# A change to a kernel

A Trainium2 kernel in Tile. Each change is traced through the code before it is run; then its result is given, and at the end why.

## The inputs

From the reference program:

~~~python
kernel_name = 'mk_prb_d1_jaxref_r4_309c20'
def setup_inputs(seed: int=0):
    np.random.seed(seed)
    _w = jnp.asarray
    def _L0_attn_setup():
        import jax, jax.numpy as jnp
        import numpy as np
        B, T, C = (8, 256, 512)
        def wkv(time_decay, time_first, k, v):
            w = -jnp.exp(time_decay)
            u = time_first
            b, t, c = k.shape
            k_t = jnp.transpose(k, (1, 0, 2))
            v_t = jnp.transpose(v, (1, 0, 2))
            def step(carry, kv):
                p, q, o = carry
                kt, vt = kv
                no = jnp.maximum(o, u + kt)
                A = jnp.exp(o - no)
                Bc = jnp.exp(u + kt - no)
                y = (A * p + Bc * vt) / (A * q + Bc)
                no2 = jnp.maximum(w + o, kt)
                A2 = jnp.exp(w + o - no2)
                B2 = jnp.exp(kt - no2)
                return ((A2 * p + B2 * vt, A2 * q + B2, no2), y)
            init = (jnp.zeros((b, c), k.dtype), jnp.zeros((b, c), k.dtype), jnp.full((b, c), -1e+38, k.dtype))
            _, y = jax.lax.scan(step, init, (k_t, v_t))
            return jnp.transpose(y, (1, 0, 2))
        key = jax.random.key(seed)
        k1, k2, k3, k4, k5 = jax.random.split(key, 5)
        x = jax.random.normal(k1, (B, T, C), dtype=jnp.float32)
        W_rvk = jax.random.normal(k2, (3 * C, C), dtype=jnp.float32) / np.sqrt(C).astype(np.float32)
        W_out = jax.random.normal(k3, (C, C), dtype=jnp.float32) / np.sqrt(C).astype(np.float32)
        time_decay = jax.random.normal(k4, (C,), dtype=jnp.float32) * 0.1
        time_first = jax.random.normal(k5, (C,), dtype=jnp.float32) * 0.1
        return {'x': x, 'W_rvk': W_rvk, 'W_out': W_out, 'time_decay': time_decay, 'time_first': time_first}
    _L0_attn_in = _L0_attn_setup()
    def _L0_ffn_setup():
        import jax, jax.numpy as jnp
        import numpy as np
        B, S, H = (2, 512, 512)
        INTER = 256
        N_ROUTED = 8
        ZERO = 4
        TOTAL = N_ROUTED + ZERO
        TOP_K = 2
        SCALE = 1.5
        key = jax.random.key(seed)
        k0, k1, k2, k3, k4, k5 = jax.random.split(key, 6)
        w = 0.02
        return {'hidden_states': jax.random.normal(k0, (B, S, H), jnp.float32), 'classifier_w': jax.random.normal(k1, (TOTAL, H), jnp.float32) * w, 'e_score_correction_bias': jax.random.normal(k2, (TOTAL,), jnp.float32) * w, 'gate_w': jax.random.normal(k3, (N_ROUTED, INTER, H), jnp.float32) * w, 'up_w': jax.random.normal(k4, (N_ROUTED, INTER, H), jnp.float32) * w, 'down_w': jax.random.normal(k5, (N_ROUTED, H, INTER), jnp.float32) * w}
    _L0_ffn_in = _L0_ffn_setup()
    _d = {'L0_attn_x': _L0_attn_in['x'], 'L0_attn_W_rvk': _L0_attn_in['W_rvk'], 'L0_attn_W_out': _L0_attn_in['W_out'], 'L0_attn_time_decay': _L0_attn_in['time_decay'], 'L0_attn_time_first': _L0_attn_in['time_first'], 'L0_ffn_classifier_w': _L0_ffn_in['classifier_w'], 'L0_ffn_e_score_correction_bias': _L0_ffn_in['e_score_correction_bias'], 'L0_ffn_gate_w': _L0_ffn_in['gate_w'], 'L0_ffn_up_w': _L0_ffn_in['up_w'], 'L0_ffn_down_w': _L0_ffn_in['down_w']}
    _x0 = _d['L0_attn_x']
    _d['L0_attn_x'] = jax.random.normal(jax.random.fold_in(jax.random.key(seed), 1), (1, 2048, 512), dtype=_x0.dtype)
    del _x0
    return _d
~~~

## The kernel

This version passes the check below. Parts that the changes do not touch are left out, as marked.

~~~python
from contextlib import ExitStack
import numpy as np
import concourse.bass as bass
import concourse.tile as tile
from concourse import mybir
from concourse._compat import with_exitstack
from concourse.masks import make_identity, make_upper_triangular
F32 = mybir.dt.float32
BF16 = mybir.dt.bfloat16
I32 = mybir.dt.int32
U16 = mybir.dt.uint16
AF = mybir.ActivationFunctionType
ALU = mybir.AluOpType
AX = mybir.AxisListType
SP = mybir.EngineType.SP
P = 128
T = 2048
C = 512
CC = C // P
TB = 512
NTB = T // TB
NJ = TB // P
NT = T // P
E = 8
ET = 12
INTER = 256
IC = INTER // P
SCALE = 1.5
EPS = 1e-5
LOW = -3.0e38
O_INIT = -1.0e38
MIXED = 2
GROUP = 32
TILES = 23
MIXED_AT = (3, 7)
MAX_TILES = 40
FAR = 8192.0
NV = 5
QW = 32
@with_exitstack
def layer(ctx: ExitStack, tc: tile.TileContext, x, w_rvk, w_out, decay, first, cls, ebias, gu, down, out):
    nc = tc.nc
    def pool(name, bufs, **kw):
        return ctx.enter_context(tc.tile_pool(name=name, bufs=bufs, **kw))
    const = pool("const", 1)
    keep = pool("keep", 1)
    xyp = pool("xy", 5)
    ewp = pool("ew", 3)
    gathered = pool("gathered", 2)
    wk1 = pool("wk1", 1)
    rows = pool("rows", 3)
    basep = pool("base", 4)
    rp = pool("route", 1)
    small = pool("small", 2)
    kvp = pool("kv", 5)
    erp = pool("er", 4)
    wk = pool("wk", 2)
    ex_p = pool("exp", 2)
    dram = pool("dram", 1, space=bass.MemoryType.DRAM)
    ps_mm = pool("ps_mm", 2, space=bass.MemoryType.PSUM)
    ps_gu = pool("ps_gu", 2, space=bass.MemoryType.PSUM)
    ps_o = pool("ps_o", 2, space=bass.MemoryType.PSUM)
    ps_tr = pool("ps_tr", 2, space=bass.MemoryType.PSUM)
    xs = dram.tile([T, C], F32, tag="xs", name="xs")
    xt = {}
    def load_x(b):
        if b < 3:
            t = ewp.tile([P, NJ, C], F32, tag="gw", name=f"x{b}")
        else:
            t = xyp.tile([P, NJ, C], F32, tag="xy", name=f"x{b}")
        for j in range(NJ):
            i = b * NJ + j
            nc.sync.dma_start(t[:, j, :], x[i * P : (i + 1) * P, :])
            xt[i] = t[:, j, :]
    wrvk_sb = {}
    def load_w(n):
        wrvk_sb[n] = keep.tile([P, CC, C], F32, tag=f"wrvk{n}", name=f"wrvk{n}")
        nc.sync.dma_start(wrvk_sb[n], w_rvk[n])
    load_x(0)
    load_w(2)
    cls_sb = const.tile([P, CC, QW], F32, tag="cls", name="cls_sb")
# ... lines 82 to 87 left out
    bias_sb = const.tile([P, ET], F32, tag="bias", name="bias_sb")
    nc.sync.dma_start(bias_sb, ebias.partition_broadcast(P))
    wdec = const.tile([P, CC], F32, tag="wdec", name="wdec")
    nc.sync.dma_start(wdec, decay)
    first_sb = const.tile([P, CC], F32, tag="first", name="first_sb")
    nc.sync.dma_start(first_sb, first)
    wout_sb = keep.tile([P, CC, C], F32, tag="wout", name="wout_sb")
    nc.sync.dma_start(wout_sb, w_out)
    def store_xn(b):
        for j in range(NJ):
            i = b * NJ + j
            nc.sync.dma_start(xs[i * P : (i + 1) * P, :], xt[i])
    ones = const.tile([P, P], BF16, tag="ones", name="ones")
    nc.vector.memset(ones, 1.0)
    blank = basep.tile([P, C], F32, tag="base", name="blank")
    nc.gpsimd.memset(blank, 0.0)
    def begin_output():
        nc.gpsimd.tensor_copy(spare[:, 1:2], mx[:, 0:1])
        for b in range(NTB):
            bs = slice(b * TB, (b + 1) * TB)
            nc.gpsimd.dma_start(out[bs, :], x[bs, :])
        nc.gpsimd.dma_start(out[T:, :], blank)
    ident = const.tile([P, P], F32, tag="ident", name="ident")
    make_identity(nc, ident)
    eps_sb = const.tile([P, 2], F32, tag="eps", name="eps_sb")
    nc.gpsimd.memset(eps_sb[:, 0:1], EPS)
    quarters = const.tile([P, ET], F32, tag="quarters", name="quarters")
    nc.gpsimd.tensor_add(quarters, ident[:, 0:ET], ident[:, QW : QW + ET])
    for q in range(2, CC):
        nc.gpsimd.tensor_add(quarters, quarters, ident[:, q * QW : q * QW + ET])
    before = const.tile([P, P], BF16, tag="before", name="before")
    make_upper_triangular(nc, before, 1.0, diag=False)
    rank = const.tile([P, ET], F32, tag="rank", name="rank")
    for n in range(ET):
        nc.gpsimd.memset(rank[:, n : n + 1], float(ET - n))
    def iota(shape, pattern, cm, tag, dt, base=0):
        i32 = rp.tile([P, *shape], I32, tag=f"{tag}_i", name=f"{tag}_i")
        nc.gpsimd.iota(i32, pattern=pattern, base=base, channel_multiplier=cm)
        t = const.tile([P, *shape], dt, tag=tag, name=tag)
        nc.gpsimd.tensor_copy(t, i32)
        return t
    lane = iota([P], [[1, P]], 0, "lane", BF16)
    tiles128 = iota([MAX_TILES], [[P, MAX_TILES]], 0, "tiles128", BF16)
    tiles_f = iota([MAX_TILES], [[P, MAX_TILES]], 0, "tiles_f", F32)
    number = iota([MIXED], [[1, MIXED]], 0, "number", F32, 1)
    expert = iota([E], [[1, E]], 0, "expert", F32)
    tok_j = iota([2, NT], [[0, 2], [1, NT]], 0, "tok_j", BF16, 1)
    tok_p = iota([1], [[0, 1]], 1, "tok_p", F32)
    spare = iota([2], [[0, 2]], 1, "spare", F32, T + P)
    vals = rp.tile([P, 2, NT, NV], BF16, tag="vals", name="vals")
    nc.gpsimd.tensor_copy(vals[:, :, :, 0], tok_j)
    nc.gpsimd.tensor_copy(vals[:, :, :, 1], tok_p.unsqueeze(1).to_broadcast([P, 2, NT]))
    one8 = rp.tile([P, E], F32, tag="one8", name="one8")
    nc.gpsimd.memset(one8, 1.0)
    hotb = rp.tile([P, NT + 1, E], BF16, tag="hotb", name="hotb")
    nc.gpsimd.memset(hotb[:, NT, :], 0.0)
    state = []
    for c in range(CC):
        s = const.tile([P, 5], F32, tag=f"state{c}", name=f"state{c}")
        nc.gpsimd.memset(s, 0.0)
        nc.gpsimd.memset(s[:, 0:1], O_INIT)
        state.append(s)
    nc.scalar.activation(eps_sb[:, 1:2], eps_sb[:, 0:1], AF.Sqrt)
    mv = const.tile([P, NT, 2], F32, tag="mv", name="mv")
    rstd = const.tile([P, NT], F32, tag="rstd", name="rstd")
    shift = const.tile([P, NT], F32, tag="shift", name="shift")
    xnT = {}
    pl = ps_o.tile([P, NT, ET], F32, tag="o", name="pl")
    def norm(b):
        js = slice(b * NJ, (b + 1) * NJ)
        for j in range(NJ):
            i = b * NJ + j
            st = small.tile([P, 6], F32, tag="st", name=f"st{i}")
            nc.vector.bn_stats(st, xt[i])
            nc.vector.bn_aggr(mv[:, i, :], st)
        var = mv[:, js, 1]
        ve = small.tile([P, NJ], F32, tag="ve", name=f"ve{b}")
        nc.vector.tensor_scalar_add(ve, var, EPS)
        sd = small.tile([P, NJ], F32, tag="sd", name=f"sd{b}")
        nc.scalar.activation(sd, var, AF.Sqrt, bias=eps_sb[:, 0:1])
        r0 = small.tile([P, NJ], F32, tag="r0", name=f"r0{b}")
        nc.vector.reciprocal(r0, sd)
        sq = small.tile([P, NJ], F32, tag="sq", name=f"sq{b}")
        nc.vector.tensor_mul(sq, r0, r0)
        nc.vector.tensor_mul(sq, sq, ve)
        nc.vector.tensor_scalar(sq, sq, -0.5, 1.5, ALU.mult, ALU.add)
        nc.vector.tensor_mul(rstd[:, js], r0, sq)
        nc.vector.scalar_tensor_tensor(shift[:, js], mv[:, js, 0], -1.0, rstd[:, js], ALU.mult, ALU.mult)
        for j in range(NJ):
            i = b * NJ + j
            t, r = xt[i], rstd[:, i : i + 1]
            if j % 2 == 0:
                nc.vector.tensor_scalar(t, t, mv[:, i, 0:1], r, ALU.subtract, ALU.mult)
            else:
                nc.scalar.activation(t, t, AF.Identity, bias=shift[:, i : i + 1], scale=r)
        store_xn(b)
    def turn_block(b):
        xnT[b] = xyp.tile([P, CC, TB], F32, tag="xy", name=f"xnT{b}")
        for c in range(CC):
            if c % 2 == 0:
                pt = ps_tr.tile([P, TB], F32, tag="tr", name=f"pt{b}_{c}")
            else:
                pt = ps_gu.tile([P, TB], F32, tag="gu", name=f"pt{b}_{c}")
            for j in range(NJ):
                nc.tensor.transpose(pt[:, j * P : (j + 1) * P], xt[b * NJ + j][:, c * P : (c + 1) * P], ident)
            nc.scalar.copy(xnT[b][:, c, :], pt)
    lgs = {}
    def logits(b):
        lg = ps_tr.tile([P, TB], F32, tag="tr", name=f"lg{b}")
        for c in range(CC):
            nc.tensor.matmul(
                lg[c * QW : (c + 1) * QW, :],
                cls_sb[:, c, :],
                xnT[b][:, c, :],
                start=True,
                stop=True,
                tile_position=(0, c * QW),
            )
        lgs[b] = rows.tile([P, TB], F32, tag="rb", name=f"lgs{b}")
        nc.scalar.copy(lgs[b], lg)
    def add_quarters(b):
        for j in range(NJ):
            nc.tensor.matmul(
                pl[:, b * NJ + j, :], lgs[b][:, j * P : (j + 1) * P], quarters, start=True, stop=True
            )
    yT, kvr = {}, {}
    def project(b, c, parts=(("k", 2), ("v", 1), ("r", 0))):
        n = f"{b}_{c}"
        for name, m in parts:
            ps = ps_mm.tile([P, TB], F32, tag="mm", name=f"p{name}{n}")
            for k in range(CC):
                nc.tensor.matmul(
                    ps,
                    wrvk_sb[m][:, k, c * P : (c + 1) * P],
                    xnT[b][:, k, :],
                    start=(k == 0),
                    stop=(k == CC - 1),
                )
                if k < CC - 1:
                    yield
            t = (erp if name == "r" else kvp).tile([P, TB], F32, tag=name, name=f"{name}{n}")
            if name == "r":
                nc.scalar.activation(t, ps, AF.Exp, scale=-1.0)
            else:
                nc.scalar.copy(t, ps)
            kvr[b, c, name] = t
            yield
    def scan(b, c):
        n = f"{b}_{c}"
        s = state[c]
        w, cf = wdec[:, c : c + 1], cfac[:, c : c + 1]
        k = kvr[b, c, "k"]
        if c == 0:
            yT[b] = xyp.tile([P, CC, TB], F32, tag="xy", name=f"yT{b}")
        obv = wk.tile([P, 3, TB + 1], F32, tag="obv", name=f"obv{n}")
        nc.vector.tensor_copy(obv[:, :, 0:1], s[:, 0:3].unsqueeze(2))
        o, bs, bvs = (obv[:, m, 0:TB] for m in range(3))
        o2, b2, bv = (obv[:, m, 1 : TB + 1] for m in range(3))
        nc.vector.tensor_tensor_scan(o2, w.to_broadcast([P, TB]), k, s[:, 0:1], ALU.add, ALU.max)
        a2 = wk.tile([P, TB], F32, tag="a2", name=f"a2{n}")
        nc.vector.scalar_tensor_tensor(a2, o, w, o2, ALU.add, ALU.subtract)
        nc.vector.tensor_sub(b2, k, o2)
        yield
        nc.scalar.activation(a2, a2, AF.Exp)
        nc.scalar.activation(b2, b2, AF.Exp)
        yield
        v = kvr[b, c, "v"]
        sums = wk1.tile([P, 2, TB], F32, tag="sums", name=f"sums{n}")
        sq, sp = sums[:, 0, :], sums[:, 1, :]
        nc.vector.tensor_tensor_scan(sq, bs, a2, s[:, 3:4], ALU.add, ALU.mult)
        nc.vector.tensor_mul(bv, b2, v)
        nc.vector.tensor_tensor_scan(sp, bvs, a2, s[:, 4:5], ALU.add, ALU.mult)
        er = kvr[b, c, "r"]
        den = wk1.tile([P, TB], F32, tag="den", name=f"den{n}")
        nc.vector.scalar_tensor_tensor(den, b2, cf, sq, ALU.mult, ALU.add)
        nc.vector.scalar_tensor_tensor(den, er, 1.0, den, ALU.add, ALU.mult)
        num = wk.tile([P, TB], F32, tag="a2", name=f"num{n}")
        nc.vector.scalar_tensor_tensor(num, bv, cf, sp, ALU.mult, ALU.add)
        yield
        if b + 1 < NTB:
            nc.gpsimd.tensor_copy(s[:, 0:3].unsqueeze(2), obv[:, :, TB : TB + 1])
            nc.scalar.copy(s[:, 3:5].unsqueeze(2), sums[:, :, TB - 1 : TB])
        nc.vector.reciprocal(den, den)
        nc.vector.tensor_mul(yT[b][:, c, :], num, den)
        yield
    units = [(b, c) for b in range(NTB) for c in range(CC)]
    LEAD = 4
    def whole(gen):
        for _ in gen:
            pass
    def all_products():
        for name, m in (("k", 2), ("v", 1), ("r", 0)):
            for u in range(2):
                yield from project(*units[u], ((name, m),))
        for u in range(2, len(units)):
            yield from project(*units[u])
    products = all_products()
    def fill(n):
        for _ in range(n):
            next(products, None)
    manual = ExitStack()
    manual.enter_context(tc.manual_schedule())
    warm = ps_mm.tile([P, TB], F32, tag="mm", name="warm")
    for _ in range(26):
        nc.tensor.matmul(
            warm, ones, ones.unsqueeze(1).to_broadcast([P, TB // P, P]), start=True, stop=True
        )
    norm(0)
    turn_block(0)
    for b in range(NTB):
        if b + 1 < NTB:
            norm(b + 1)
        fill(1 if b else 2)
        logits(b)
        fill(1 if b else 3)
        if b + 1 < NTB:
            turn_block(b + 1)
        add_quarters(b)
    def wide(tag, n=1):
        shape = [P, NT, ET] if n == 1 else [P, n, NT, ET]
        return rp.tile(shape, F32, tag=tag, name=tag)
    def narrow(tag):
        return rp.tile([P, NT], F32, tag=tag, name=tag)
    def per_expert(a):
        return a.unsqueeze(2).to_broadcast([P, NT, ET])
    def per_tile(a, n=ET):
        return a.unsqueeze(1).to_broadcast([P, NT, n])
    mx = narrow("mx")
    nc.vector.tensor_reduce(mx, pl, AX.X, ALU.max)
    probs = wide("probs")
    nc.vector.tensor_tensor(probs, pl, per_expert(mx), ALU.subtract)
    nc.scalar.activation(probs, probs, AF.Exp)
    nc.scalar.activation(wdec, wdec, AF.Exp)
    begin_output()
    sm = narrow("sm")
# ... lines 323 to 328 left out
    def best(n):
        top = narrow("top")
        nc.vector.tensor_reduce(top, biased, AX.X, ALU.max)
        h = hot[:, n]
        nc.vector.tensor_tensor(h, biased, per_expert(top), ALU.is_equal)
        nc.vector.tensor_tensor(h, h, per_tile(rank), ALU.mult)
        at = narrow("at")
        nc.vector.tensor_reduce(at, h, AX.X, ALU.max)
        nc.vector.tensor_tensor(h, h, per_expert(at), ALU.is_equal)
# ... lines 338 to 340 left out
    nc.vector.tensor_add(hotb[:, :NT, :], hot[:, 0, :, :E], hot[:, 1, :, :E])
    fill(9)
    pc = ps_o.tile([P, NT + 1, E], F32, tag="o", name="pc")
    nc.tensor.matmul(
        pc, ones, hotb[:, NT, :].unsqueeze(1).to_broadcast([P, NT + 1, E]), start=True, stop=False
    )
    for j in range(NT):
        nc.tensor.matmul(
            pc[:, j + 1 :, :],
            ones,
            hotb[:, j, :].unsqueeze(1).to_broadcast([P, NT - j, E]),
            start=False,
            stop=False,
        )
    nc.tensor.matmul(pc, before, hotb, start=False, stop=True)
    hot8 = rp.tile([P, 2, NT, E], F32, tag="hot8", name="hot8")
    nc.vector.tensor_copy(hot8, hot[:, :, :, :E])
    real = rp.tile([P, 2, NT], F32, tag="real", name="real")
    nc.vector.tensor_reduce(real, hot8, AX.X, ALU.add)
    far = rp.tile([P, 2, NT], F32, tag="far", name="far")
    nc.vector.tensor_scalar(far, real, -FAR, FAR, ALU.mult, ALU.add)
    nc.vector.tensor_tensor(hot, hot, probs.unsqueeze(1).to_broadcast([P, 2, NT, ET]), ALU.mult)
    wts = rp.tile([P, 2, NT], F32, tag="wts", name="wts")
    nc.vector.tensor_reduce(wts, hot[:, :, :, :E], AX.X, ALU.add)
    nc.vector.tensor_scalar_mul(wts, wts, 0.5 * SCALE)
    for n in range(3):
        nc.vector.tensor_copy(vals[:, :, :, 2 + n], wts)
        if n < 2:
            nc.vector.tensor_sub(wts, wts, vals[:, :, :, 2 + n])
    def narrow8(tag, dt=F32):
        return rp.tile([P, E], dt, tag=tag, name=tag)
    up_i = narrow8("up_i", I32)
    nc.vector.tensor_scalar(up_i, pc[:, NT, :], GROUP - 1.0, 0.0, ALU.add, ALU.max)
    split_i = const.tile([P, 2, E], I32, tag="split_i", name="split_i")
    nc.vector.tensor_single_scalar(split_i[:, 0, :], up_i, 2 * T - P, ALU.bitwise_and)
    nc.vector.tensor_single_scalar(split_i[:, 1, :], up_i, P - GROUP, ALU.bitwise_and)
    split = rp.tile([P, 2, E], F32, tag="split", name="split")
# ... lines 378 to 381 left out
    turns = rp.tile([P, 2, E], F32, tag="turns", name="turns")
    taken = rp.tile([P, 2, E], F32, tag="taken", name="taken")
# ... lines 384 to 396 left out
    pos = rp.tile([P, NT, E], F32, tag="pos", name="pos")
    nc.vector.tensor_tensor(pos, pc[:, :NT, :], per_tile(base, E), ALU.add)
    there = rp.tile([P, 2, E], F32, tag="there", name="there")
# ... lines 400 to 410 left out
    moved = rp.tile([P, NT, E], F32, tag="moved", name="moved")
# ... lines 412 to 414 left out
    picked = rp.tile([P, 2, NT, E], F32, tag="picked", name="picked")
# ... lines 416 to 418 left out
    slot = rp.tile([P, 2, NT], F32, tag="slot", name="slot")
    nc.vector.tensor_reduce(slot, picked, AX.X, ALU.add)
    slot_i = const.tile([P, 2, NT], I32, tag="slot_i", name="slot_i")
    nc.vector.tensor_copy(slot_i, slot)
    low_i = rp.tile([P, 2, NT], I32, tag="low_i", name="low_i")
    nc.vector.tensor_single_scalar(low_i, slot_i, P - 1, ALU.bitwise_and)
    low = rp.tile([P, 2, NT], BF16, tag="low", name="low")
    nc.vector.tensor_copy(low, low_i)
    high_b = rp.tile([P, 2, NT], BF16, tag="high_b", name="high_b")
    nc.vector.tensor_sub(far, far, low)
    nc.vector.tensor_add(high_b, far, slot)
    def place_tiles():
        later = rp.tile([P, MAX_TILES, E - 1], F32, tag="later", name="later")
        nc.vector.tensor_tensor(
            later,
            tiles_f.unsqueeze(2).to_broadcast([P, MAX_TILES, E - 1]),
            ends[:, : E - 1].unsqueeze(1).to_broadcast([P, MAX_TILES, E - 1]),
            ALU.is_ge,
        )
        which = rp.tile([P, MAX_TILES + 1], F32, tag="which", name="which")
        nc.vector.tensor_reduce(which[:, :MAX_TILES], later, AX.X, ALU.add)
        nc.vector.tensor_scalar_mul(which[:, MAX_TILES:], ends[:, E - 1 :], 1.0 / P)
        which_i = const.tile([P, MAX_TILES + 1], I32, tag="which_i", name="which_i")
        nc.vector.tensor_copy(which_i, which)
        return which_i
    NK = 2 * NT
    lowhot = xyp.tile([P, NK, P], BF16, tag="xy", name="lowhot")
    pi = ps_o.tile([P, NV, MAX_TILES], F32, tag="o", name="pi")
    fill(18)
    for m in range(2):
        ks = slice(m * NT, (m + 1) * NT)
        nc.vector.tensor_tensor(
            lowhot[:, ks, :],
            lane.unsqueeze(1).to_broadcast([P, NT, P]),
            low[:, m].unsqueeze(2).to_broadcast([P, NT, P]),
            ALU.is_equal,
        )
        hh = rp.tile([P, NT, MAX_TILES], BF16, tag="hh", name=f"hh{m}")
        nc.vector.tensor_tensor(
            hh,
            tiles128.unsqueeze(1).to_broadcast([P, NT, MAX_TILES]),
            high_b[:, m].unsqueeze(2).to_broadcast([P, NT, MAX_TILES]),
            ALU.is_equal,
        )
        tok = ewp.tile([P, NT, NV, MAX_TILES], BF16, tag="gw", name=f"tok{m}")
        nc.vector.tensor_tensor(
            tok,
            hh.unsqueeze(2).to_broadcast([P, NT, NV, MAX_TILES]),
            vals[:, m].unsqueeze(3).to_broadcast([P, NT, NV, MAX_TILES]),
            ALU.mult,
        )
        for j in range(NT):
            k = m * NT + j
            nc.tensor.matmul(pi, lowhot[:, k, :], tok[:, j], start=(k == 0), stop=(k == NK - 1))
        if m == 0:
            which_i = place_tiles()
            fill(7)
    nc.vector.tensor_scalar_mul(wdec, wdec, -1.0)
    cfac = const.tile([P, CC], F32, tag="cfac", name="cfac")
    nc.vector.tensor_add(cfac, first_sb, wdec)
    nc.scalar.activation(cfac, cfac, AF.Exp)
    zero = rp.tile([P, 2, NT], F32, tag="zero", name="zero")
    nc.vector.tensor_reduce(zero, hot[:, :, :, E:], AX.X, ALU.add)
    zw = const.tile([P, NT], F32, tag="zw", name="zw")
    nc.vector.tensor_add(zw, zero[:, 0], zero[:, 1])
    nc.vector.tensor_scalar_mul(zw, zw, SCALE)
    pis = rp.tile([P, NV, MAX_TILES], F32, tag="pis", name="pis")
    nc.vector.tensor_copy(pis, pi)
    token = rp.tile([P, MAX_TILES], F32, tag="token", name="token")
    nc.vector.scalar_tensor_tensor(token, pis[:, 0], float(P), pis[:, 1], ALU.mult, ALU.add)
    token_i = const.tile([P, MAX_TILES], I32, tag="token_i", name="token_i")
    nc.vector.tensor_scalar(token_i, token, -float(P), 0.0, ALU.add, ALU.max)
    empty = rp.tile([P, MAX_TILES], F32, tag="empty", name="empty")
    nc.vector.tensor_scalar(empty, token, float(P), spare[:, 0:1], ALU.is_lt, ALU.mult)
    to_i = const.tile([P, MAX_TILES], I32, tag="to_i", name="to_i")
    nc.vector.scalar_tensor_tensor(to_i, token, -float(P), empty, ALU.add, ALU.add)
    wplace = const.tile([P, MAX_TILES], F32, tag="wplace", name="wplace")
    nc.vector.tensor_add(wplace, pis[:, 3], pis[:, 4])
    nc.vector.tensor_add(wplace, wplace, pis[:, 2])
    late = rp.tile([P, 1 + MIXED], F32, tag="late", name="late")
    nc.vector.tensor_single_scalar(late[:, 0:1], tok_p, float(P - GROUP), ALU.is_ge)
    nc.vector.tensor_add(late[:, 1:], token[:, :MIXED], empty[:, :MIXED])
    nc.vector.tensor_scalar(late[:, 1:], late[:, 1:], spare[:, 0:1], late[:, 0:1], ALU.subtract, ALU.mult)
    late_i = const.tile([P, MIXED], I32, tag="late_i", name="late_i")
    nc.vector.tensor_scalar(late_i, late[:, 1:], spare[:, 0:1], -float(P), ALU.add, ALU.add)
    turn8 = rp.tile([P, 2, E], F32, tag="turn8", name="turn8")
    nc.vector.tensor_mul(turn8, turns, taken)
    owns = rp.tile([P, MIXED, 2, E], F32, tag="owns", name="owns")
# ... lines 507 to 515 left out
    owner = rp.tile([P, MIXED, 2], F32, tag="owner", name="owner")
    nc.vector.tensor_reduce(owner, owns, AX.X, ALU.add)
    owner_i = const.tile([P, MIXED, 2], I32, tag="owner_i", name="owner_i")
# ... lines 519 to 521 left out
    for m, at in enumerate(MIXED_AT):
        seq.insert(at, m)
    def column(i):
        return seq[i] if i < TILES else 0
    def is_mixed(i):
        return i < TILES and seq[i] < MIXED
    parts = [(i, h) for i in range(TILES) for h in range(1 + is_mixed(i))]
    ahead = [sum(p[0] < i for p in parts) for i in range(TILES + 1)]
    def gather(i, token=token_i):
        xg = gathered.tile([P, C], F32, tag="xg", name=f"xg{i}")
        nc.gpsimd.indirect_dma_start(
            out=xg,
            out_offset=None,
            in_=xs,
            in_offset=bass.IndirectOffsetOnAxis(ap=token[:, column(i) : column(i) + 1], axis=0),
        )
        st.setdefault(i, {"w": [], "e": [], "d": []})["xg"] = xg
    def fetch(i, h=0, which=None):
# ... lines 540 to 549 left out
        w = ewp.tile([P, CC, 2 * INTER], F32, tag="gw", name=f"gw{i}_{h}")
# ... lines 551 to 554 left out
    def fetch_down(i, h=0):
        d = ewp.tile([P, IC, C], F32, tag="dw", name=f"dw{i}_{h}")
        nc.sync.dma_start(d, down[bass.ds(st[i]["e"][h], 1)].rearrange("o p c n -> p (o c) n"))
        st[i]["d"].append(d)
    fetched = {"w": 0, "d": 0}
    def fetch_parts(what, i):
        while fetched[what] < min(ahead[i] + 3, len(parts)):
            (fetch if what == "w" else fetch_down)(*parts[fetched[what]])
            fetched[what] += 1
    def product(i, out_, lhs, rhs, c, last):
        if not is_mixed(i):
            nc.tensor.matmul(out_, lhs[:, c, :], rhs[0][:, c, :], start=(c == 0), stop=(c == last))
# ... lines 567 to 577 left out
    def turn(i):
        pt = ps_tr.tile([P, CC, P], F32, tag="tr", name=f"px{i}")
        for c in range(CC):
            nc.tensor.transpose(pt[:, c, :], st[i]["xg"][:, c * P : (c + 1) * P], ident)
        xgT = wk1.tile([P, CC, P], F32, tag="xgT", name=f"xgT{i}")
        nc.scalar.copy(xgT, pt)
        st[i]["xgT"] = xgT
    def flip(i):
        xp = wk1.tile([P, 2, C], U16, tag="xp", name=f"xp{i}")
        nc.scalar.copy(xp, st[i]["xg"].bitcast(U16).rearrange("p (c h) -> p h c", h=2))
        xq = ex_p.tile([P, 2 * CC, P], U16, tag="xq", name=f"xq{i}")
        nc.sync.dma_start_transpose(xq, xp.rearrange("p h c -> p (h c)"))
        st[i]["xq"] = xq
    def unite(i):
        xgT = wk1.tile([P, CC, P], F32, tag="xgT", name=f"xgT{i}")
        nc.scalar.copy(
            xgT.bitcast(U16).rearrange("p c (t h) -> p c t h", h=2),
            st[i]["xq"].rearrange("p (h c) t -> p c t h", h=2),
        )
        st[i]["xgT"] = xgT
    def up(i, cs):
        if 0 in cs:
            st[i]["pg"] = ps_gu.tile([P, 2, INTER], F32, tag="gu", name=f"pg{i}")
        pg = st[i]["pg"]
        for c in cs:
            product(i, pg, st[i]["xgT"], st[i]["w"], c, CC - 1)
    def activate(i):
        pg = st[i]["pg"]
        th = wk1.tile([P, INTER], F32, tag="th", name=f"th{i}")
        nc.scalar.activation(th, pg[:, 0, :], AF.Tanh, scale=0.5)
        nc.vector.scalar_tensor_tensor(th, th, 1.0, pg[:, 0, :], ALU.add, ALU.mult)
        act = ex_p.tile([P, INTER], F32, tag="act", name=f"act{i}")
        nc.vector.tensor_mul(act, th, pg[:, 1, :])
        st[i]["act"] = act
    def turn_act(i):
        pt = ps_tr.tile([P, IC, P], F32, tag="tr", name=f"pa{i}")
        for c in range(IC):
            nc.tensor.transpose(pt[:, c, :], st[i]["act"][:, c * P : (c + 1) * P], ident)
        actT = wk1.tile([P, IC, P], F32, tag="ap", name=f"actT{i}")
        nc.scalar.copy(actT, pt)
        st[i]["actT"] = actT
    def flip_act(i):
        ap = wk1.tile([P, 2, INTER], U16, tag="ap", name=f"ap{i}")
        nc.scalar.copy(ap, st[i]["act"].bitcast(U16).rearrange("p (c h) -> p h c", h=2))
        aq = wk1.tile([P, 2 * IC, P], U16, tag="aq", name=f"aq{i}")
        nc.sync.dma_start_transpose(aq, ap.rearrange("p h c -> p (h c)"))
        st[i]["aq"] = aq
    def unite_act(i):
        actT = wk1.tile([P, IC, P], F32, tag="actT", name=f"actT{i}")
        nc.scalar.copy(
            actT.bitcast(U16).rearrange("p c (t h) -> p c t h", h=2),
            st[i]["aq"].rearrange("p (h c) t -> p c t h", h=2),
        )
        st[i]["actT"] = actT
    def finish(i, weight=wplace, to=to_i):
        po = ps_o.tile([P, C], F32, tag="o", name=f"po{i}")
        for c in range(IC):
            product(i, po, st[i]["actT"], st[i]["d"], c, IC - 1)
        yo = rows.tile([P, C], F32, tag="rb", name=f"yo{i}")
        nc.scalar.activation(yo, po, AF.Identity, scale=weight[:, column(i) : column(i) + 1])
        k = column(i)
        def scatter(ps, index):
            nc.gpsimd.indirect_dma_start(
                out=out,
                out_offset=bass.IndirectOffsetOnAxis(ap=index, axis=0),
                in_=yo[ps],
                in_offset=None,
                compute_op=ALU.add,
            )
# ... lines 647 to 652 left out
    held = []
    def scatter_held():
        while held:
            held.pop()()
# ... lines 657 to 670 left out
    def second_half(i, n):
        if i + 1 < n:
            unite(i + 1)
        if i + 2 < n:
            flip(i + 2)
        if i > 1:
            finish(i - 2)
        if i == n - 1:
            finish(i - 1)
        if i > 0:
            fetch_parts("d", i - 1)
    xrows, orows = {}, {}
    def read_xn(b, js=range(NJ)):
        if b >= NTB - 2:
            t = ewp.tile([P, NJ, C], F32, tag="gw", name=f"xrows{b}")
        for j in js:
            i = b * NJ + j
            if b >= NTB - 2:
                xrows[i] = t[:, j, :]
            else:
                xrows[i] = basep.tile([P, C], F32, tag="base", name=f"xrow{i}")
            nc.sync.dma_start(xrows[i], xs[i * P : (i + 1) * P, :])
    def read_out(b):
        t = xyp.tile([P, NJ, C], F32, tag="xy", name=f"orows{b}")
        for j in range(NJ):
            i = b * NJ + j
            orows[i] = t[:, j, :]
            nc.sync.dma_start(orows[i], out[i * P : (i + 1) * P, :])
            nc.vector.scalar_tensor_tensor(
                orows[i], xrows[i], zw[:, i : i + 1], orows[i], ALU.mult, ALU.add
            )
    def attention(b, js=range(NJ)):
        for j in js:
            i = b * NJ + j
            if i < (NTB - 2) * NJ - 2:
                po = ps_tr.tile([P, C], F32, tag="tr", name=f"pw{i}")
            elif j >= 2 if i in orows else j % 2 == 1:
                po = ps_mm.tile([P, C], F32, tag="mm", name=f"pw{i}")
            else:
                po = ps_o.tile([P, C], F32, tag="o", name=f"pw{i}")
            if i == NT - 1:
                for h, ph in enumerate((po, ps_tr.tile([P, C // 2], F32, tag="tr", name="pw_last"))):
                    hs = slice(h * C // 2, (h + 1) * C // 2)
                    for c in range(CC):
                        nc.tensor.matmul(
                            ph[:, : C // 2],
                            yT[b][:, c, j * P : (j + 1) * P],
                            wout_sb[:, c, hs],
                            start=(c == 0),
                            stop=(c == CC - 1),
                        )
                        yield
                    nc.vector.tensor_add(orows[i][:, hs], orows[i][:, hs], ph[:, : C // 2])
                    nc.sync.dma_start(out[i * P : (i + 1) * P, hs], orows[i][:, hs])
                continue
            for c in range(CC):
                nc.tensor.matmul(
                    po,
                    yT[b][:, c, j * P : (j + 1) * P],
                    wout_sb[:, c, :],
                    start=(c == 0),
                    stop=(c == CC - 1),
                )
                yield
            if i in orows:
                nc.vector.tensor_add(orows[i], orows[i], po)
                nc.sync.dma_start(out[i * P : (i + 1) * P, :], orows[i])
            else:
                nc.vector.scalar_tensor_tensor(
                    xrows[i], xrows[i], zw[:, i : i + 1], po, ALU.mult, ALU.add
                )
                nc.gpsimd.dma_start(out[i * P : (i + 1) * P, :], xrows[i], accum_op=ALU.add)
    gather(0)
    gather(1)
    for i in range(2):
        fetch(i)
        fetch_down(i)
        fetched["w"] += 1
        fetched["d"] += 1
    fill(2)
    stages = [scan(*u) for u in units]
    next(stages[0])
    fill(3)
    next(stages[0])
    fill(4)
    next(stages[0])
    flip(0)
    flip(1)
    fill(5)
    next(stages[0])
    gather(2)
    unite(0)
    UNIT = 19.0
    after = {12: (0, 0), 13: (0, 1), 18: (0, 2), 19: (0, 3), 32: (1, 0), 33: (1, 1), 40: (1, 2), 41: (1, 3)}
    groups = 3 * (len(units) - LEAD) - 2 + len(after)
    total = groups * 3.43 + TILES * 5.2
    table = []
    def plan(at, what, *args):
        table.append((at, iter([(what, *args)]) if args else what))
    for u in range(1, len(units)):
        for at in (0, 4, 6, 12):
            plan((u - 1) * UNIT - 7 + at, stages[u])
    one = total / groups / CC
    for m in range(groups):
        if m in after:
            b, j = after[m]
            group = attention(b, [j])
            plan(CC * m * one - 16, read_xn, b, [j])
            plan(CC * (m + 2 - j % 2) * one + 1, group)
        else:
            group = products
        for k in range(CC):
            plan((CC * m + k) * one, group)
    spread = (total - 12) / TILES
    for i in range(TILES):
        plan(4 + spread * i, first_half, i, TILES)
        plan(4 + spread * (i + 0.6), second_half, i, TILES)
    plan(6 + spread * (TILES - 1), read_xn, NTB - 2)
    plan(7 + spread * TILES, read_xn, NTB - 1)
    plan(4 + spread * TILES, turn_act, TILES - 1)
    plan(7 + spread * TILES, finish, TILES - 1)
    for _, work in sorted(table, key=lambda entry: entry[0]):
        todo = next(work, None)
        if todo:
            todo[0](*todo[1:])
    whole(attention(NTB - 2))
    manual.close()
    count = nc.values_load(
        which_i[0:1, MAX_TILES : MAX_TILES + 1],
        min_val=0,
        max_val=MAX_TILES,
        skip_runtime_bounds_check_because="a sum of E counts of at most 16, with 4096 places in all",
    )
    with tc.If(count > TILES):
        with tc.For_i(TILES, MAX_TILES, 1) as i:
# ... lines 806 to 808 left out
            ):
                cols[name] = small.tile([P, 1], dt, tag=f"col_{name}", name=f"col_{name}")
# ... lines 811 to 824 left out
):
    import concourse.bacc as bacc
    from concourse.bass_utils import run_bass_kernel_spmd
    def arr(a):
        return np.asarray(a)
    def rows(w):
        return arr(w).reshape(-1, CC, P).transpose(2, 1, 0)
# ... lines 832 to 846 left out
    for name, a in laid.items():
        a = np.ascontiguousarray(a)
        arrays[f"in_{name}_dram"] = a
        args.append(
            nc.dram_tensor(f"in_{name}_dram", a.shape, mybir.dt.from_np(a.dtype), kind="ExternalInput").ap()
        )
    args.append(nc.dram_tensor("out_0_dram", (T + P, C), F32, kind="ExternalOutput").ap())
# ... lines 854 to 858 left out
~~~

## The check

Each version is built for the chip and then run in the instruction-level simulator with its race detector on. The run must end, and the outputs must be finite and agree with the reference within bounds. A version can fail by a data race, a semaphore race, a deadlock, NaN or inf, wrong values, a read of memory that it has not written, or a refusal by the build. The simulator fills memory that was never written with NaN and refuses most reads of bytes that still belong to an earlier tile. Tile gives a tile its slot at its first write; tiles of one tag take their slots in the order in which the code first writes them, while other ready work may be reordered; a deadlock over slots is found when the kernel is built. The race detector takes semaphore waits and drains, with what follows from them, as order. Queue order serves between TensorE's matmuls and transposes, except in the row-tile case below; on another engine it does not order a compute instruction's write after an earlier compute instruction's read, whatever the distance. It also counts as data races, when nothing orders them, two engines on one PSUM bank and 32-partition quadrant, reads included; two matmuls from different row tiles of one tiling mode into one bank and quadrant; and two Pool instructions in which different Q7 cores both read or both write the same 16 partitions, the cores being counted from each operand's start partition. A wait on an engine's compute instruction covers its earlier compute instructions. Most reads of SBUF or PSUM bytes last written under another tensor's name are refused, padding included.

## Change 1, to the kernel above

~~~diff
--- before.py
+++ after.py
@@ -36,6 +36,7 @@
 MAX_TILES = 40
 FAR = 8192.0
 NV = 5
+HALF = TB // 2
 QW = 32
 @with_exitstack
 def layer(ctx: ExitStack, tc: tile.TileContext, x, w_rvk, w_out, decay, first, cls, ebias, gu, down, out):
@@ -47,20 +48,20 @@
     xyp = pool("xy", 5)
     ewp = pool("ew", 3)
     gathered = pool("gathered", 2)
-    wk1 = pool("wk1", 1)
     rows = pool("rows", 3)
     basep = pool("base", 4)
-    rp = pool("route", 1)
     small = pool("small", 2)
     kvp = pool("kv", 5)
     erp = pool("er", 4)
-    wk = pool("wk", 2)
-    ex_p = pool("exp", 2)
+    sump = pool("sums", 1)
+    five = pool("five", 2)
     dram = pool("dram", 1, space=bass.MemoryType.DRAM)
     ps_mm = pool("ps_mm", 2, space=bass.MemoryType.PSUM)
     ps_gu = pool("ps_gu", 2, space=bass.MemoryType.PSUM)
     ps_o = pool("ps_o", 2, space=bass.MemoryType.PSUM)
     ps_tr = pool("ps_tr", 2, space=bass.MemoryType.PSUM)
+    routing = ExitStack()
+    rp = routing.enter_context(tc.tile_pool(name="route", bufs=1))
     xs = dram.tile([T, C], F32, tag="xs", name="xs")
     xt = {}
     def load_x(b):
@@ -126,17 +127,19 @@
         t = const.tile([P, *shape], dt, tag=tag, name=tag)
         nc.gpsimd.tensor_copy(t, i32)
         return t
-    lane = iota([P], [[1, P]], 0, "lane", BF16)
-    tiles128 = iota([MAX_TILES], [[P, MAX_TILES]], 0, "tiles128", BF16)
+    lane = iota([P, 2], [[1, P], [0, 2]], 0, "lane", BF16)
+    tiles128 = iota([MAX_TILES, 2], [[P, MAX_TILES], [0, 2]], 0, "tiles128", BF16)
     tiles_f = iota([MAX_TILES], [[P, MAX_TILES]], 0, "tiles_f", F32)
     number = iota([MIXED], [[1, MIXED]], 0, "number", F32, 1)
     expert = iota([E], [[1, E]], 0, "expert", F32)
-    tok_j = iota([2, NT], [[0, 2], [1, NT]], 0, "tok_j", BF16, 1)
+    tok_j = iota([2, NT // 2, 2], [[0, 2], [2, NT // 2], [1, 2]], 0, "tok_j", BF16, 1)
     tok_p = iota([1], [[0, 1]], 1, "tok_p", F32)
     spare = iota([2], [[0, 2]], 1, "spare", F32, T + P)
-    vals = rp.tile([P, 2, NT, NV], BF16, tag="vals", name="vals")
-    nc.gpsimd.tensor_copy(vals[:, :, :, 0], tok_j)
-    nc.gpsimd.tensor_copy(vals[:, :, :, 1], tok_p.unsqueeze(1).to_broadcast([P, 2, NT]))
+    vals = rp.tile([P, 2, NT // 2, NV, 2], BF16, tag="vals", name="vals")
+    nc.gpsimd.tensor_copy(vals[:, :, :, 0, :], tok_j)
+    nc.gpsimd.tensor_copy(
+        vals[:, :, :, 1, :], tok_p.unsqueeze(1).unsqueeze(2).to_broadcast([P, 2, NT // 2, 2])
+    )
     one8 = rp.tile([P, E], F32, tag="one8", name="one8")
     nc.gpsimd.memset(one8, 1.0)
     hotb = rp.tile([P, NT + 1, E], BF16, tag="hotb", name="hotb")
@@ -239,12 +242,12 @@
         k = kvr[b, c, "k"]
         if c == 0:
             yT[b] = xyp.tile([P, CC, TB], F32, tag="xy", name=f"yT{b}")
-        obv = wk.tile([P, 3, TB + 1], F32, tag="obv", name=f"obv{n}")
+        obv = wk1.tile([P, 3, TB + 1], F32, tag="obv", name=f"obv{n}")
         nc.vector.tensor_copy(obv[:, :, 0:1], s[:, 0:3].unsqueeze(2))
         o, bs, bvs = (obv[:, m, 0:TB] for m in range(3))
         o2, b2, bv = (obv[:, m, 1 : TB + 1] for m in range(3))
         nc.vector.tensor_tensor_scan(o2, w.to_broadcast([P, TB]), k, s[:, 0:1], ALU.add, ALU.max)
-        a2 = wk.tile([P, TB], F32, tag="a2", name=f"a2{n}")
+        a2 = wk1.tile([P, TB], F32, tag="a2", name=f"a2{n}")
         nc.vector.scalar_tensor_tensor(a2, o, w, o2, ALU.add, ALU.subtract)
         nc.vector.tensor_sub(b2, k, o2)
         yield
@@ -258,33 +261,153 @@
         nc.vector.tensor_mul(bv, b2, v)
         nc.vector.tensor_tensor_scan(sp, bvs, a2, s[:, 4:5], ALU.add, ALU.mult)
         er = kvr[b, c, "r"]
-        den = wk1.tile([P, TB], F32, tag="den", name=f"den{n}")
+        den, num = sq, a2
+        if b + 1 < NTB:
+            nc.vector.tensor_copy(s[:, 3:5].unsqueeze(2), sums[:, :, TB - 1 : TB])
         nc.vector.scalar_tensor_tensor(den, b2, cf, sq, ALU.mult, ALU.add)
         nc.vector.scalar_tensor_tensor(den, er, 1.0, den, ALU.add, ALU.mult)
-        num = wk.tile([P, TB], F32, tag="a2", name=f"num{n}")
         nc.vector.scalar_tensor_tensor(num, bv, cf, sp, ALU.mult, ALU.add)
         yield
         if b + 1 < NTB:
             nc.gpsimd.tensor_copy(s[:, 0:3].unsqueeze(2), obv[:, :, TB : TB + 1])
-            nc.scalar.copy(s[:, 3:5].unsqueeze(2), sums[:, :, TB - 1 : TB])
         nc.vector.reciprocal(den, den)
         nc.vector.tensor_mul(yT[b][:, c, :], num, den)
         yield
+    wsum = {}
+    left, owed = {}, []
+    def weights(m, k):
+        return wrvk_sb[m][:, 2 * k : 2 * k + 2, :]
+    def sum_weights():
+        for n in (2, 3, 4):
+            wsum[n] = sump.tile([P, 2, C], F32, tag=f"T{n}", name=f"T{n}")
+        nc.vector.tensor_sub(wsum[3], weights(1, 1), weights(1, 0))
+        nc.vector.tensor_add(wsum[2], wsum[3], weights(2, 0))
+        nc.vector.tensor_sub(wsum[4], weights(2, 1), wsum[2])
+    def sum_first_weights():
+        wsum[1] = weights(1, 0)
+        nc.vector.tensor_sub(wsum[1], weights(1, 0), weights(2, 0))
+    def part(b, k, t):
+        return xnT[b][:, 2 * k : 2 * k + 2, t * HALF : (t + 1) * HALF]
+    def sum_tokens(b, n):
+        S = {}
+        if b in left:
+            S = left[b]
+        left[b] = S
+        S[n] = sump.tile([P, 2, HALF], F32, tag=f"S{n}", name=f"S{n}_{b}")
+        if n == 1:
+            nc.vector.tensor_add(S[1], part(b, 0, 1), part(b, 1, 1))
+        elif n == 2:
+            nc.vector.tensor_sub(S[2], S[1], part(b, 0, 0))
+        elif n == 3:
+            nc.vector.tensor_sub(S[3], part(b, 0, 0), part(b, 0, 1))
+        else:
+            nc.vector.tensor_sub(S[4], part(b, 1, 0), S[2])
+    def factors(b, n):
+        return {
+            1: lambda: (part(b, 0, 0), weights(2, 0)),
+            2: lambda: (part(b, 1, 0), weights(2, 1)),
+            3: lambda: (left[b][4], weights(1, 1)),
+            4: lambda: (part(b, 1, 1), wsum[4]),
+            5: lambda: (left[b][1], wsum[1]),
+            6: lambda: (left[b][2], wsum[2]),
+            7: lambda: (left[b][3], wsum[3]),
+        }[n]()
+    def seven(b, c):
+        n = f"{b}_{c}"
+        cs = slice(c * P, (c + 1) * P)
+        def bank(pool_, tag, name):
+            return pool_.tile([P, TB], F32, tag=tag, name=f"{name}{n}")
+        def place(pool_, name):
+            kvr[b, c, name] = pool_.tile([P, TB], F32, tag=name, name=f"{name}{n}")
+            return kvr[b, c, name]
+        def multiply(ps, m, begin, end):
+            a, w = factors(b, m)
+            for k in range(2):
+                nc.tensor.matmul(
+                    ps[:, :HALF],
+                    w[:, k, cs],
+                    a[:, k, :],
+                    start=(begin and k == 0),
+                    stop=(end and k == 1),
+                    skip_group_check=True,
+                )
+        def add(dst, src):
+            nc.vector.tensor_add(dst, dst, src)
+        def r_step(k):
+            nc.tensor.matmul(
+                pr, wrvk_sb[0][:, k, cs], xnT[b][:, k, :], start=(k == 0), stop=(k == CC - 1)
+            )
+        def next_sums(ns):
+            if c == CC - 1 and b + 1 < NTB:
+                for m in ns:
+                    owed.append(lambda m=m: sum_tokens(b + 1, m))
+        p1 = bank(ps_mm, "mm", "p1_")
+        multiply(p1, 1, True, False)
+        k = place(kvp, "k")
+        nc.scalar.copy(k[:, :HALF], p1[:, :HALF])
+        yield
+        pr = bank(ps_tr, "tr", "pr")
+        r_step(0)
+        yield
+        emit_owed()
+        r_step(1)
+        yield
+        multiply(p1, 6, False, False)
+        v = place(kvp, "v")
+        nc.scalar.copy(v[:, :HALF], p1[:, :HALF])
+        yield
+        p3 = bank(ps_mm, "mm", "p3_")
+        multiply(p3, 5, True, False)
+        m5 = five.tile([P, HALF], F32, tag="m5", name=f"m5_{n}")
+        nc.scalar.copy(m5, p3[:, :HALF])
+        yield
+        p2 = bank(ps_tr, "tr", "p2_")
+        multiply(p2, 2, True, True)
+        owed.append(lambda: add(k[:, :HALF], p2[:, :HALF]))
+        next_sums((1, 2))
+        yield
+        multiply(p1, 7, False, False)
+        nc.scalar.copy(v[:, HALF:], p1[:, :HALF])
+        next_sums((3,))
+        yield
+        r_step(2)
+        emit_owed()
+        yield
+        r_step(3)
+        r = place(erp, "r")
+        nc.scalar.activation(r, pr, AF.Exp, scale=-1.0)
+        yield
+        multiply(p1, 4, False, True)
+        nc.scalar.copy(k[:, HALF:], p1[:, :HALF])
+        yield
+        multiply(p3, 3, False, True)
+        owed.append(lambda: add(v[:, :HALF], p3[:, :HALF]))
+        owed.append(lambda: add(v[:, HALF:], m5))
+        next_sums((4,))
+        yield
+    def emit_owed(force=False):
+        while owed and (force or not head):
+            owed.pop(0)()
+    head = True
     units = [(b, c) for b in range(NTB) for c in range(CC)]
-    LEAD = 4
+    LEAD = 2
     def whole(gen):
         for _ in gen:
             pass
     def all_products():
         for name, m in (("k", 2), ("v", 1), ("r", 0)):
-            for u in range(2):
+            for u in range(LEAD):
                 yield from project(*units[u], ((name, m),))
-        for u in range(2, len(units)):
-            yield from project(*units[u])
+        for u in range(LEAD, len(units)):
+            yield from seven(*units[u])
+        emit_owed()
     products = all_products()
     def fill(n):
         for _ in range(n):
             next(products, None)
+    def emit(n):
+        for _ in range(n):
+            owed.pop(0)()
     manual = ExitStack()
     manual.enter_context(tc.manual_schedule())
     warm = ps_mm.tile([P, TB], F32, tag="mm", name="warm")
@@ -297,6 +420,10 @@
     for b in range(NTB):
         if b + 1 < NTB:
             norm(b + 1)
+        else:
+            sum_weights()
+            for n in range(1, 5):
+                sum_tokens(0, n)
         fill(1 if b else 2)
         logits(b)
         fill(1 if b else 3)
@@ -363,12 +490,14 @@
     wts = rp.tile([P, 2, NT], F32, tag="wts", name="wts")
     nc.vector.tensor_reduce(wts, hot[:, :, :, :E], AX.X, ALU.add)
     nc.vector.tensor_scalar_mul(wts, wts, 0.5 * SCALE)
+    pairs = wts.rearrange("p m (j a) -> p m j a", a=2)
     for n in range(3):
-        nc.vector.tensor_copy(vals[:, :, :, 2 + n], wts)
+        nc.vector.tensor_copy(vals[:, :, :, 2 + n, :], pairs)
         if n < 2:
-            nc.vector.tensor_sub(wts, wts, vals[:, :, :, 2 + n])
+            nc.vector.tensor_sub(pairs, pairs, vals[:, :, :, 2 + n, :])
     def narrow8(tag, dt=F32):
         return rp.tile([P, E], dt, tag=tag, name=tag)
+    sum_first_weights()
     up_i = narrow8("up_i", I32)
     nc.vector.tensor_scalar(up_i, pc[:, NT, :], GROUP - 1.0, 0.0, ALU.add, ALU.max)
     split_i = const.tile([P, 2, E], I32, tag="split_i", name="split_i")
@@ -442,37 +571,48 @@
         nc.vector.tensor_copy(which_i, which)
         return which_i
     NK = 2 * NT
-    lowhot = xyp.tile([P, NK, P], BF16, tag="xy", name="lowhot")
     pi = ps_o.tile([P, NV, MAX_TILES], F32, tag="o", name="pi")
-    fill(18)
-    for m in range(2):
-        ks = slice(m * NT, (m + 1) * NT)
+    fill(16)
+    H = NT // 2
+    def in_pairs(a, m):
+        return a[:, m].rearrange("p (j a) -> p j a", a=2)
+    tok0 = ewp.tile([P, H, NV, MAX_TILES, 2], BF16, tag="gw", name="tok0")
+    tok1 = ewp.tile([P, H, NV, MAX_TILES, 2], BF16, tag="gw", name="tok1")
+    lowhot = ewp.tile([P, NK // 2, P, 2], BF16, tag="gw", name="lowhot")
+    for m, tok in enumerate((tok0, tok1)):
+        ks = slice(m * H, (m + 1) * H)
         nc.vector.tensor_tensor(
-            lowhot[:, ks, :],
-            lane.unsqueeze(1).to_broadcast([P, NT, P]),
-            low[:, m].unsqueeze(2).to_broadcast([P, NT, P]),
+            lowhot[:, ks],
+            lane.unsqueeze(1).to_broadcast([P, H, P, 2]),
+            in_pairs(low, m).unsqueeze(2).to_broadcast([P, H, P, 2]),
             ALU.is_equal,
         )
-        hh = rp.tile([P, NT, MAX_TILES], BF16, tag="hh", name=f"hh{m}")
+        hh = rp.tile([P, H, MAX_TILES, 2], BF16, tag="hh", name=f"hh{m}")
         nc.vector.tensor_tensor(
             hh,
-            tiles128.unsqueeze(1).to_broadcast([P, NT, MAX_TILES]),
-            high_b[:, m].unsqueeze(2).to_broadcast([P, NT, MAX_TILES]),
+            tiles128.unsqueeze(1).to_broadcast([P, H, MAX_TILES, 2]),
+            in_pairs(high_b, m).unsqueeze(2).to_broadcast([P, H, MAX_TILES, 2]),
             ALU.is_equal,
         )
-        tok = ewp.tile([P, NT, NV, MAX_TILES], BF16, tag="gw", name=f"tok{m}")
         nc.vector.tensor_tensor(
             tok,
-            hh.unsqueeze(2).to_broadcast([P, NT, NV, MAX_TILES]),
-            vals[:, m].unsqueeze(3).to_broadcast([P, NT, NV, MAX_TILES]),
+            hh.unsqueeze(2).to_broadcast([P, H, NV, MAX_TILES, 2]),
+            vals[:, m].unsqueeze(3).to_broadcast([P, H, NV, MAX_TILES, 2]),
             ALU.mult,
         )
         for j in range(NT):
             k = m * NT + j
-            nc.tensor.matmul(pi, lowhot[:, k, :], tok[:, j], start=(k == 0), stop=(k == NK - 1))
+            nc.tensor.matmul(
+                pi,
+                lowhot[:, k // 2, :, k % 2],
+                tok[:, j // 2, :, :, j % 2],
+                start=(k == 0),
+                stop=(k == NK - 1),
+            )
         if m == 0:
-            which_i = place_tiles()
-            fill(7)
+            fill(2)
+    which_i = place_tiles()
+    emit(3)
     nc.vector.tensor_scalar_mul(wdec, wdec, -1.0)
     cfac = const.tile([P, CC], F32, tag="cfac", name="cfac")
     nc.vector.tensor_add(cfac, first_sb, wdec)
@@ -703,7 +843,7 @@
         for j in js:
             i = b * NJ + j
             if i < (NTB - 2) * NJ - 2:
-                po = ps_tr.tile([P, C], F32, tag="tr", name=f"pw{i}")
+                po = ps_o.tile([P, C], F32, tag="o", name=f"pw{i}")
             elif j >= 2 if i in orows else j % 2 == 1:
                 po = ps_mm.tile([P, C], F32, tag="mm", name=f"pw{i}")
             else:
@@ -740,6 +880,9 @@
                     xrows[i], xrows[i], zw[:, i : i + 1], po, ALU.mult, ALU.add
                 )
                 nc.gpsimd.dma_start(out[i * P : (i + 1) * P, :], xrows[i], accum_op=ALU.add)
+    routing.close()
+    wk1 = pool("wk1", 1)
+    ex_p = pool("exp", 2)
     gather(0)
     gather(1)
     for i in range(2):
@@ -747,29 +890,31 @@
         fetch_down(i)
         fetched["w"] += 1
         fetched["d"] += 1
-    fill(2)
+    fill(4)
+    emit(1)
     stages = [scan(*u) for u in units]
     next(stages[0])
-    fill(3)
-    next(stages[0])
+    emit(2)
     fill(4)
-    next(stages[0])
-    flip(0)
-    flip(1)
-    fill(5)
-    next(stages[0])
-    gather(2)
-    unite(0)
-    UNIT = 19.0
-    after = {12: (0, 0), 13: (0, 1), 18: (0, 2), 19: (0, 3), 32: (1, 0), 33: (1, 1), 40: (1, 2), 41: (1, 3)}
-    groups = 3 * (len(units) - LEAD) - 2 + len(after)
+    turn(0)
+    emit(1)
+    head = False
+    DONE = 11 + 9 + 16 + 2 + 8
+    STEPS = 2 * 3 * CC + 11 * (len(units) - LEAD)
+    UNIT = 17.6
+    after = {11: (0, 0), 12: (0, 1), 17: (0, 2), 18: (0, 3), 31: (1, 0), 32: (1, 1), 39: (1, 2), 40: (1, 3)}
+    groups = (STEPS - DONE) // CC + len(after)
     total = groups * 3.43 + TILES * 5.2
     table = []
     def plan(at, what, *args):
         table.append((at, iter([(what, *args)]) if args else what))
+    for at in (0, 3, 9):
+        plan(at, stages[0])
     for u in range(1, len(units)):
         for at in (0, 4, 6, 12):
-            plan((u - 1) * UNIT - 7 + at, stages[u])
+            plan((u - 1) * UNIT + 10 + at, stages[u])
+    plan(2, flip, 1)
+    plan(3, gather, 2)
     one = total / groups / CC
     for m in range(groups):
         if m in after:
@@ -781,6 +926,8 @@
             group = products
         for k in range(CC):
             plan((CC * m + k) * one, group)
+    last = max(set(range(groups)) - set(after))
+    plan(CC * (last + 1) * one + 1, products)
     spread = (total - 12) / TILES
     for i in range(TILES):
         plan(4 + spread * i, first_half, i, TILES)
~~~

### Trace

1. The hunks in order.
 - `HALF` = 256. Pools: `wk1` and `exp` open later, `wk` goes, `sums` and `five` come, `route` moves to its own ExitStack.
 - `lane`, `tiles128`, `tok_j`, `vals` become pair-interleaved.
 - `scan`: `obv` and `a2` in `wk1` (one buffer), `den, num = sq, a2`, and the state copy moves to VectorE.
 - New seven-product code: `T2`..`T4`, `S1`..`S4`, `m5`, banks in tags `mm` and `tr`, and an `owed` list. `LEAD` is 2.
 - `sum_weights` and `sum_tokens` at the last block, `sum_first_weights` in place.
 - `lowhot` moves to tag `gw`.
 - `attention` for i < 6 moves from `ps_tr` to `ps_o`.
 - `routing.close()`, a new head, and new plan times.

2. Is the algebra right? Take A11=part(0,0), A12=part(1,0), A21=part(0,1), A22=part(1,1), B11=weights(2,0), B21=weights(2,1), B12=weights(1,0), B22=weights(1,1). S1=A21+A22, S2=S1-A11, S3=A11-A21, S4=A12-S2. T3=B22-B12, T2=T3+B11, T4=B21-T2, T1=B12-B11. Bank p1 goes P1, +P6, +P7, +P4, and the last is k's second half (P4 carries the sign through the negated T4). v's first half is P1+P6, then plus p3 = P5+P3. v's second half is P1+P6+P7 plus m5 = P5. k's first half is P1+P2. All four are Winograd's results.

3. Do the accumulations keep their bits? Among the seven products, `start` is true only at k = 0 of products 1, 5 and 2. Each of p1, p3 and p2 has its own bank, so no other clear falls between. The PSUM page allows a synchronised read in the middle of a group, and Tile orders the same-bank accesses. The values stand.

4. Is weights(1,0) overwritten too early? Steps before `sum_first_weights()`: 2+3, then 2 for each of three blocks, makes 11; plus `fill(9)` makes 20. The v projections for units 0 and 1 are steps 9 to 16. `sum_weights` read the old value at the last block. Later seven-units read only T1 there. Both earlier readers come first.

5. Do the head counts meet? 20+16 = 36: 24 projection steps, 11 of unit 2, 1 of unit 3. `fill(2)` makes 38. Owed then holds unit 2's three adds, and `emit(3)` takes them. `fill(4)` runs unit 3's steps 4 to 7 and owes k's add, S1, S2, S3; `emit(1)` and `emit(2)` leave S3. The next `fill(4)` adds two v adds and S4, and `emit(1)` takes S3. p3 and p2 of unit 3 need unit 2's banks, which `emit(3)` has freed. Unit 4 finds S4 owed, and its step 3 emits it before its product 3 at step 11. DONE = 46, STEPS = 24+154 = 178, 132 steps remain = 33 groups, so groups = 41. The last extra call of `products` emits the tail.

6. Do `S` buffers get rewritten while read? S1 and S2 for b+1 are owed after products 6 and 5 of c = 3, S3 after product 7, S4 after product 3. Each follows its last old reader.

7. `lowhot` in `gw`: 16·128·2·2 = 8192 bytes, equal to the 8192 of an x block. lowhot, tok0, tok1 take the slots of x0..x2, whose reads end with `turn_block` and `store_xn`. `yT0` takes x3's slot. The pair indexing `k // 2`, `k % 2` matches the layout j = 2·(j//2)+a of `tok_j`.

8. `obv` with one buffer: unit u's last stage is at (u-1)·17.6+22 and unit u+1's first at 17.6u+10, so 17.6u+4.4 comes before it. The state is copied from `sums` before `den` overwrites `sq`. This closes by program order and Tile's dependencies.

9. `attention` in `ps_o`, two slots, shared with `finish`'s `po`. total = 41·3.43+23·5.2 = 260.23; one = 260.23/164 = 1.5868; spread = 248.23/23 = 10.793. An attention pair is evacuated only on its generator's fifth call, at `CC * (m + 2 - j % 2) * one + 1`. First pair, m = 11, 12: starts at 69.8 and 76.2, evacuation at 83.5. `second_half` runs at 4+spread·(i+0.6): 75.2 for i = 6 and 86.0 for i = 7. Neither falls where both slots are held.

10. Second pair, m = 17, 18: starts at 107.9 and 114.2, evacuation at 121.59. `second_half(10)` at 118.40 calls `finish(8)`, whose po finds pw2 and pw3 in both slots. Does anything on VectorE before pw2's evacuation need work behind `finish(8)`? The unit 7 stages fall at 115.6, 119.6 (ScalarE exps) and 121.60, the last just behind the evacuation. The products step at 120.6 is a unit's sixth, which emits nothing. So VectorE can reach pw2's evacuation, and if only per-engine order is kept this pair gets through.

11. Third pair, m = 31, 32: pw4 starts at 124·one = 196.8, pw5 at 203.1; both are evacuated at 132·one+1 = 210.45. `second_half(18)` at 4+10.793·18.6 = 204.74 calls `finish(16)`, so po16 wants a third slot. Unit 12's stages are at 11·17.6+10 = 203.6, 207.6, 209.6. What is queued:
 - TensorE: po16's matmul waits for a slot, which pw4's release gives first.
 - ScalarE: `nc.scalar.activation(yo, po, ...)` waits on po16; behind it, at 207.6, stands `nc.scalar.activation(a2, a2, AF.Exp)` for unit 12.
 - VectorE: at 209.6 `nc.vector.tensor_tensor_scan(sq, bs, a2, ...)` needs that exp, and pw4's `scalar_tensor_tensor` at 210.45 stands behind it.

 The ring is closed: slot → VectorE evacuation → scan → exp → yo → po16 → slot. The PSUM page calls the ScalarE and VectorE queues strict FIFO, so at run time nothing overtakes. The code is inside `tc.manual_schedule()`, whose name says written order is kept; a builder that moved pw4's evacuation ahead of the scan would break the ring.

12. Did the removed placement have this? `ps_tr` there was not touched by `finish`, so the held pair did not block po. The hidden `first_half` can add waits, not release pw4, since only the attention generator's fifth call reads it.

13. Remaining places. pw6 uses `ps_o` alone and pw7 uses `mm` after the last p1 copy at m = 38 and the final owed add at about 248.5, before pw7 at 253.9. `routing.close()` comes after the printed uses of `rp`; later readers use `const` tiles. The space total cannot be formed from the printed lines.

14. Weighing: arithmetic, bits, weight overwrite and owed counts close. The third attention pair in `ps_o` holds both slots across a `finish`, with a dependency ring through three in-order queues. The slot deadlock is the forecast; the doubt is whether the schedule keeps written order.

Verdict before the run: it deadlocks (chance of passing: 30 in 100).

### Result

The version deadlocked.

~~~text
DeadlockException: Deadlock detected!
Tile dw19_0_2376 (needed by I-2377, InstDMACopy from kernel.py::697) is waiting for a slot of tag 'dw' of pool 'ew' (bufs=3); all of that tag's slots are held by dw16_0_2156, dw17_0_2233, dw18_0_2314.
Tile po16_2368 (needed by I-2369, InstMatmult from kernel.py::706) is waiting for a slot of tag 'o' of pool 'ps_o' (bufs=2); all of that tag's slots are held by pw4_2319, pw5_2352.
If the tiles on a line above must be live at the same time, raise bufs= for their tag or give some of them another tag.
  line 1001, in kernel: with tile.TileContext(nc) as tc:
~~~

## Trying a fix

Step 11 found this fault. The message's po16 waits for tag o, whose slots are held by pw4 and pw5; dw19 waits in turn on finish(16). The repair must release pw4 before po16's first write, for which one changed plan time suffices.

~~~diff
--- before.py
+++ after.py
@@ -922,5 +922,5 @@
             group = attention(b, [j])
             plan(CC * m * one - 16, read_xn, b, [j])
-            plan(CC * (m + 2 - j % 2) * one + 1, group)
+            plan(CC * (m + 1) * one + 1, group)
         else:
             group = products
~~~

pw4 is now evacuated at 128·one+1 = 204.1, before second_half(18) at 204.74; pw2 at 115.3, before 118.40. Odd groups keep their times, so po16 finds a released slot in written order. The remaining windows in which pr and p2 hold both ps_tr slots, about 220.6 to 223.7 and 238.0 to 241.2, meet no printed half. Left-out lines, the space total and values after the build remain the risk. Chance of passing: 75 in 100.

The patched version passed the check.

The run confirms that the earlier read of pw4 removes the deadlock; the patched version was not run on a chip. The patch cures the fault and leaves the change whole. It gives up one group of slack before VectorE reads the first row of each pair. "Odd groups keep their times" is false: rows with odd `j`, in groups 12, 18, 32 and 40, keep them. The time given for pw2, 115.3, rounds to 115.2. "must release pw4 before po16's first write" is too strong: an evacuation behind po16 but ahead of the VectorE work that depends on po16 would open this ring too, as it does for the second pair.

## Why change 1 failed

A tag with two slots can serve a third tile without a wait on later work only if a release stands earlier in written order than that tile's first write. This comes from Tile's slots and from `tc.manual_schedule()`, under which the instruction that frees a slot keeps its place on its queue. Such a wait is not yet a deadlock, as the second pair shows; it becomes one here because pw4's release stands on VectorE behind unit 12's scan, which depends on po16. Before the change the pair lay in `ps_tr`, which `finish` does not use.

On a chip. The build stops while the instructions are being ordered, so no program exists and nothing reaches a chip.

The trace in hindsight. The forecast was right, by the right cause, and step 11 decided it.

Recounted and standing: 41 groups, total 260.23, spread 10.79, pair starts 69.8, 107.9 and 196.8, step counts 46 and 178.

Steps 11 and 14 left open whether the schedule keeps written order; the stop at po16 shows that the builder did not move the evacuation ahead. Step 10's claim that the second pair gets through agrees with the holders listed. The trace did not foresee the dw19 line, which is a consequence. The patched version's pass also bears out steps 2 to 5 as far as the check's values reach, and the space total that step 13 could not form was no obstacle.

To carry over. When tiles move into a tag shared with another stage under a manual schedule, lay the planned hold times of all that tag's tiles side by side, and check that the instruction which frees a slot does not sit on its queue behind work that depends on the waiting tile.
